# A change to a kernel

A Trainium2 kernel in Tile for eight cores. Each change is traced through the code before it is run; then its result is given, and at the end why.

## The inputs

From the reference program:

~~~python
kernel_name = 'mk_metaformer_d1_conv_nchw768_r4_69ce9d'
~~~

The reference program's inputs, by name, type and shape, before any split over the cores:

~~~text
x: bfloat16 [8, 192, 16, 16]
L0_conv_Wq: bfloat16 [192, 192]
L0_conv_Wk: bfloat16 [192, 192]
L0_conv_Wv: bfloat16 [192, 192]
L0_conv_Wb: bfloat16 [192, 12]
L0_conv_Wo: bfloat16 [192, 192]
L0_ffn_router_w: bfloat16 [192, 8]
L0_ffn_w_gate: bfloat16 [8, 192, 192]
L0_ffn_w_up: bfloat16 [8, 192, 192]
L0_ffn_w_down: bfloat16 [8, 192, 192]
L0_ffn_ws_gate: bfloat16 [192, 768]
L0_ffn_ws_up: bfloat16 [192, 768]
L0_ffn_ws_down: bfloat16 [768, 192]
L0_ffn_sg_w: bfloat16 [192, 1]
L0_ffn_sg_b: bfloat16 [1]
~~~

## The kernel

This version passes the check below.

~~~python
import numpy as np
import ml_dtypes
import concourse.tile as tile
from concourse import mybir, bass
A = mybir.AluOpType
AF = mybir.ActivationFunctionType
BF = mybir.dt.bfloat16
F32 = mybir.dt.float32
I32T = mybir.dt.int32
def input_shard_spec():
    return {"x": (("core_a", "core_b", "hbm"), None, None, None)}
def _constants():
    bf = ml_dtypes.bfloat16
    c = np.zeros((128, 944), np.float32)
    p = np.arange(128)
    c[:, 0:128] = np.eye(128)
    c[:, 128:256] = (p[:, None] // 16) == (p[None] // 16)
    q, j = np.meshgrid(p % 32, np.arange(32), indexing="ij")
    same = (q // 16) == (j // 16)
    quad = (q // 4) == (j // 4)
    c[:, 256:288] = -1.0 * (quad & (q < j))
    c[:, 288:320] = -1.0 * (same & ~quad & (q > j))
    c[:, 320:352] = same & (q <= j)
    c[:, 352:384] = (q == j)
    c[:, 384:400] = (p[:, None] % 16) == np.arange(16)[None]
    c[:, 400] = (p % 32) < 16
    c[:, 401] = (p % 32) >= 16
    for g in range(2):
        for r in range(96):
            c[r, 416 + g * 192 + 2 * r + g] = 1.0
    c[:, 816:944] = (p[:, None] // 32) == (p[None] // 32)
    return c.astype(bf)
def kernel(tc, ins, outs):
    nc = tc.nc
    V, S, G, T = nc.vector, nc.scalar, nc.gpsimd, nc.tensor
    out = outs[0]
    const_d = nc.inline_tensor(_constants(), name="ktab")
    from contextlib import ExitStack
    with tc.sbuf_pool(name="w", bufs=1) as wp, tc.sbuf_pool(name="a", bufs=1) as sb, \
            tc.psum_pool(name="ps", bufs=4) as pp, ExitStack() as late:
        pools = {}
        def bank(dt=F32, n=512, tag="b"):
            pool, bufs = {"b": (pp, 2), "f": (pp, 2), "o": (pools.get("c"), 2), "m": (pools.get("c"), 1), "s": (pools.get("c"), 1)}[tag]
            return pool.tile([128, n], dt, name="bk", tag=tag, bufs=bufs)
        def rsqrt(v, shape, name):
            y = sb.tile(shape, F32, name=name + "_y")
            a = sb.tile(shape, F32, name=name + "_a")
            q = sb.tile(shape, F32, name=name + "_q")
            V.tensor_scalar(y[:].bitcast(I32T), v.bitcast(I32T), -0.5, float(0x5F3759DF), A.mult, A.add)
            if shape[1:] == [1]:
                V.scalar_tensor_tensor(a[:], y[:], v, y[:], A.mult, A.mult)
            else:
                V.tensor_tensor(a[:], y[:], y[:], A.mult)
                V.tensor_tensor(a[:], a[:], v, A.mult)
            V.tensor_scalar(q[:], a[:], 0.375, -1.25, A.mult, A.add)
            V.tensor_tensor(q[:], q[:], a[:], A.mult)
            V.scalar_tensor_tensor(y[:], q[:], 1.875, y[:], A.add, A.mult)
            return y
        x = wp.tile([96, 2, 256], BF, name="x")
        nc.sync.dma_start(out=x[:], in_=ins["x"][0:1].rearrange("o (p g) a b -> p (o g) (a b)", g=2))
        onesC = wp.tile([128, 128], BF, name="onesC")
        V.memset(onesC[:], 1.0 / 256.0)
        wc = wp.tile([96, 2, 588], BF, name="wc")
        def chan(ap):
            return ap.rearrange("(p g) d -> p g d", g=2)
        nc.sync.dma_start(out=wc[:, :, 192:384], in_=chan(ins["L0_conv_Wk"][:, :]))
        nc.sync.dma_start(out=wc[:, :, 0:192], in_=chan(ins["L0_conv_Wq"][:, :]))
        dm = wp.tile([128, 2], F32, name="dm")
        V.memset(dm[:], 0.0)
        S.activation(dm[:], dm[:], AF.Silu)
        kt = wp.tile([128, 944], BF, name="kt")
        nc.gpsimd.dma_start(out=kt[:], in_=const_d[:, :])
        nc.sync.dma_start(out=wc[:, :, 384:396], in_=chan(ins["L0_conv_Wb"][:, :]))
        nc.sync.dma_start(out=wc[:, :, 396:588], in_=chan(ins["L0_conv_Wv"][:, :]))
        wo = wp.tile([128, 2, 192], BF, name="wo")
        nc.sync.dma_start(out=wo[:, 0, :], in_=ins["L0_conv_Wo"][0:128, :])
        nc.sync.dma_start(out=wo[0:64, 1, :], in_=ins["L0_conv_Wo"][128:192, :])
        rw = wp.tile([96, 2, 9], BF, name="rw")
        nc.sync.dma_start(out=rw[:, :, 0:8], in_=chan(ins["L0_ffn_router_w"][:, :]))
        nc.sync.dma_start(out=rw[:, :, 8:9], in_=chan(ins["L0_ffn_sg_w"][:, :]))
        sgb = wp.tile([128, 1], BF, name="sgb")
        nc.sync.dma_start(out=sgb[:], in_=ins["L0_ffn_sg_b"][:].unsqueeze(0).broadcast_to([128, 1]))
        wsg = wp.tile([96, 2, 768], BF, name="wsg")
        nc.sync.dma_start(out=wsg[:], in_=chan(ins["L0_ffn_ws_gate"][:, :]))
        wsu = wp.tile([96, 2, 768], BF, name="wsu")
        nc.sync.dma_start(out=wsu[:], in_=chan(ins["L0_ffn_ws_up"][:, :]))
        wsd = wp.tile([128, 6, 192], BF, name="wsd")
        nc.sync.dma_start(out=wsd[:], in_=ins["L0_ffn_ws_down"][:, :].rearrange("(p i) d -> p i d", i=6))
        wg = wp.tile([96, 2, 8, 192], BF, name="wg")
        wu = wp.tile([96, 2, 8, 192], BF, name="wu")
        for e in range(8):
            nc.sync.dma_start(out=wg[:, :, e, :], in_=ins["L0_ffn_w_gate"][e:e + 1].rearrange("o (p g) d -> p (o g) d", g=2))
            nc.sync.dma_start(out=wu[:, :, e, :], in_=ins["L0_ffn_w_up"][e:e + 1].rearrange("o (p g) d -> p (o g) d", g=2))
        wd = wp.tile([128, 12, 192], BF, name="wd")
        nc.sync.dma_start(out=wd[:], in_=ins["L0_ffn_w_down"][:, :, :].rearrange("e h d -> (e h) d").rearrange("(p i) d -> p i d", i=12))
        ident = kt[:, 0:128]
        bd16 = kt[:, 128:256]
        mNT = kt[:, 256:288]
        mOff = kt[:, 288:320]
        mP = kt[:, 320:352]
        i16 = kt[:, 384:400]
        bd32 = kt[:, 816:944].rearrange("p (q w) -> p q w", q=4)
        def isel(g):
            return kt[0:96, 416 + 192 * g:608 + 192 * g]
        NdX = sb.tile([128, 24, 128], BF, name="NdX")
        MtX = sb.tile([128, 24, 128], BF, name="MtX")
        KP = sb.tile([128, 24, 256], BF, name="KP")
        WU = sb.tile([128, 24, 32], BF, name="WU")
        Ac = sb.tile([128, 2, 256], BF, name="Ac")
        Bc = sb.tile([128, 2, 256], BF, name="Bc")
        Qc = sb.tile([128, 2, 256], BF, name="Qc")
        Oc = sb.tile([128, 2, 256], BF, name="Oc")
        zz = wp.tile([128, 512], BF, name="zz")
        kn = sb.tile([128, 2, 256], BF, name="kn")
        bk = sb.tile([128, 2, 256], BF, name="bk")
        qn = sb.tile([128, 2, 256], BF, name="qn")
        V.memset(NdX[:], 0.0)
        for t_ in (kn, bk, qn):
            G.memset(t_[:, :, 192:256], 0.0)
        G.memset(zz[:], 0.0)
        G.memset(KP[:, :, 128:256], 0.0)
        G.memset(MtX[:], 0.0)
        for t_ in (Ac, Bc, Qc, Oc):
            G.memset(t_[:, :, 192:256], 0.0)
        meo = wp.tile([128, 2], F32, name="meo")
        sbh = sb.tile([128, 1], F32, name="sbh")
        G.tensor_copy(meo[:], kt[:, 400:402])
        G.tensor_scalar(sbh[:], sgb[:], 0.5, None, A.mult)
        pm = bank()
        for g in range(2):
            T.matmul(pm[0:96, 0:256], onesC[0:96, 0:96], x[:, g, :], start=(g == 0), stop=(g == 1))
        xc = sb.tile([96, 2, 256], BF, name="xc")
        sq = sb.tile([96, 2, 256], BF, name="sq")
        pv = bank(tag="f")
        var = sb.tile([128, 2], F32, name="var")
        rh = sb.tile([128, 2], F32, name="rh")
        for hf in range(2):
            t = slice(128 * hf, 128 * hf + 128)
            V.scalar_tensor_tensor(xc[:, :, t], pm[0:96, t].unsqueeze(1).broadcast_to([96, 2, 128]), -256.0 / 192.0, x[:, :, t], A.mult, A.add)
            S.activation(sq[:, :, t], xc[:, :, t], AF.Square)
        for hf in range(2):
            for g in range(2):
                T.matmul(pv[:, hf:hf + 1], sq[:, g, 128 * hf:128 * hf + 128], onesC[0:96, 0:1], start=(g == 0), stop=(g == 1))
        rs_ = []
        for hf in range(2):
            one = slice(hf, hf + 1)
            V.tensor_scalar(var[:, one], pv[:, one], 256.0 / 192.0, 1e-6, A.mult, A.add)
            rs_.append(rsqrt(var[:, one], [128, 1], f"ln1{hf}"))
            V.tensor_scalar(rh[:, one], rs_[hf][:], 0.5, None, A.mult)
        vs = sb.tile([128, 2, 192], BF, name="vs")
        be = sb.tile([128, 2, 12], F32, name="be")
        ck = sb.tile([128, 2, 12], F32, name="ck")
        cv = sb.tile([128, 2, 12], F32, name="cv")
        tt = sb.tile([128, 2, 192], F32, name="tt")
        sqk = sb.tile([128, 2, 2, 192], BF, name="sqk")
        ssq = sb.tile([128, 2, 24], F32, name="ssq")
        R = sb.tile([128, 24, 64], BF, name="R")
        kT = sb.tile([128, 2, 256], BF, name="kT")
        bT = sb.tile([128, 2, 256], BF, name="bT")
        qT = sb.tile([128, 2, 256], BF, name="qT")
        KE = sb.tile([128, 2, 2, 256], BF, name="KE")
        BQ = sb.tile([128, 2, 4, 256], BF, name="BQ")
        def hd(ap):
            return ap.rearrange("p (h d) -> p h d", d=16)
        def bc(ap, n):
            return ap.unsqueeze(2).broadcast_to([128, n, 16])
        b8 = bd16.rearrange("p (c d) -> p c d", c=8)
        def blow(eng, dst, src, n):
            eng.tensor_tensor(dst.rearrange("p u (c d) -> p u c d", c=8), src.unsqueeze(2).broadcast_to([128, n, 8, 16]),
                              b8.unsqueeze(1).broadcast_to([128, n, 8, 16]), A.mult)
        rnq = [None, None]
        zf = [None, None]
        def front():
            qd = pools["q"].tile([128, 4, 512], F32, name="gq", tag="q")
            p1 = [qd[:, hf, :] for hf in range(2)]
            p2 = []
            for hf in range(2):
                t = slice(128 * hf, 128 * hf + 128)
                for g in range(2):
                    T.matmul(p1[hf][:, 0:396], xc[:, g, t], wc[:, g, 0:396], start=(g == 0), stop=(g == 1))
            for hf in range(2):
                t = slice(128 * hf, 128 * hf + 128)
                b = bank(tag="f")
                p2.append(b)
                for g in range(2):
                    T.matmul(b[:, 0:192], xc[:, g, t], wc[:, g, 396:588], start=(g == 0), stop=(g == 1))
                for g in range(2):
                    T.matmul(b[:, 192:384], xc[:, g, t], isel(g), start=(g == 0), stop=(g == 1))
            for hf in range(2):
                S.activation(kn[:, hf, 0:192], p1[hf][:, 192:384], AF.Silu, scale=rs_[hf][:, 0:1])
                S.activation(be[:, hf, :], p1[hf][:, 384:396], AF.Tanh, scale=rh[:, hf:hf + 1])
            for hf in range(2):
                S.activation(qn[:, hf, 0:192], p1[hf][:, 0:192], AF.Silu, scale=rs_[hf][:, 0:1])
            return p2
        def squares(hf, w):
            src = (qn, kn)[w]
            c = slice(12 * w, 12 * w + 12)
            V.tensor_tensor(sqk[:, hf, w], src[:, hf, 0:192], src[:, hf, 0:192], A.mult)
            V.tensor_reduce(ssq[:, hf, c], hd(sqk[:, hf, w]), mybir.AxisListType.X, A.add)
            V.tensor_scalar(ssq[:, hf, c], ssq[:, hf, c], 1e-6, None, A.add)
        Nc = sb.tile([128, 24, 32], BF, name="Nc")
        Pc = sb.tile([128, 24, 32], BF, name="Pc")
        Pr = sb.tile([128, 24, 32], BF, name="Pr")
        Mc = sb.tile([128, 24, 32], BF, name="Mc")
        Mt = sb.tile([128, 24, 32], BF, name="Mt")
        Z = [sb.tile([128, 24, 64], BF, name=f"Z{i}") for i in range(3)]
        Y = [sb.tile([128, 24, 32], BF, name=f"Y{i}") for i in range(2)]
        def spread(dst, src, u, engs):
            for r in range(4):
                s = slice(32 * r, 32 * r + 32)
                e = engs[r]
                (e.copy if e is S else e.tensor_copy)(dst[s, u, 32 * r:32 * r + 32], src[s, u, :])
        def half(hf, p2):
            u = slice(12 * hf, 12 * hf + 12)
            z = bank(BF, 1024, tag="b")
            def turn(src, o):
                for ab in range(2):
                    T.transpose(z[:, o + 128 * ab:o + 128 * ab + 128], src[:, hf, 128 * ab:128 * ab + 128], ident)
                return z[:, o:o + 256]
            squares(hf, 1)
            V.tensor_scalar(be[:, hf, :], be[:, hf, :], 0.5, 0.5, A.mult, A.add)
            zk = turn(kn, 0)
            yield 1.0
            V.reciprocal(ck[:, hf, :], ssq[:, hf, 12:24])
            V.tensor_tensor(ck[:, hf, :], ck[:, hf, :], be[:, hf, :], A.mult)
            V.tensor_tensor(hd(bk[:, hf, 0:192]), hd(kn[:, hf, 0:192]), bc(ck[:, hf, :], 12), A.mult)
            zb = turn(bk, 512)
            S.copy(kT[:, hf], zk)
            yield 0.3
            zq = turn(qn, 256)
            S.copy(qT[:, hf], zq)
            for e in range(2):
                S.activation(KE[:, hf, e, :], zk, AF.Copy, scale=meo[:, e:e + 1])
            S.activation(vs[:, hf, :], p2[hf][:, 0:192], AF.Silu, scale=rs_[hf][:, 0:1])
            rnk = rsqrt(ssq[:, hf, 12:24], [128, 12], f"l2k{hf}")
            G.tensor_copy(R[:, u, 32:48], hd(bk[:, hf, 0:192]))
            for e in range(2):
                G.tensor_scalar(BQ[:, hf, 2 + e, :], qT[:, hf], meo[:, e:e + 1], None, A.mult)
            yield 0.5
            V.tensor_copy(bT[:, hf], zb)
            for e in range(2):
                V.tensor_scalar(BQ[:, hf, e, :], bT[:, hf], meo[:, e:e + 1], None, A.mult)
            V.tensor_tensor(cv[:, hf, :], be[:, hf, :], rnk[:], A.mult)
            G.tensor_tensor(R[:, u, 48:64], hd(vs[:, hf, :]), bc(cv[:, hf, :], 12), A.mult)
            yield 0.6
            q = pools["q"].tile([128, 4, 512], F32, name="gq", tag="q")
            for w in range(2):
                lt, rt = (kT, BQ) if w == 0 else (bT, KE)
                n = 4 if w == 0 else 2
                for ab in range(2):
                    for r in range(4):
                        t = slice(128 * ab + 32 * r, 128 * ab + 32 * r + 32)
                        for p in range(4 - 2 * ab):
                            s = slice(32 * p, 32 * p + 32)
                            c0 = 192 * ab + 128 * w
                            T.matmul(q[32 * r:32 * r + 32, p, c0:c0 + 32 * n].rearrange("p (e t) -> p e t", e=n), lt[s, hf, t], rt[s, hf, :, t], start=True, stop=True)
            parts = [(0, 4, 0, 8), (1, 2, 8, 12)]
            def pair(ap):
                return ap.rearrange("p (a h) w -> p a h w", h=2)
            def evac(dst, c0, m):
                for ab, np_, u0, u1 in parts:
                    v = q[:, 0:np_, 192 * ab + c0:192 * ab + c0 + 64].rearrange("p a (h w) -> p a h w", h=2)
                    d = pair(dst[:, 12 * hf + u0:12 * hf + u1])
                    if m is None:
                        S.copy(d, v)
                    else:
                        V.tensor_tensor(d, v, m.unsqueeze(1).unsqueeze(1).broadcast_to([128, np_, 2, 32]), A.mult)
            evac(Nc, 0, mNT)
            spread(NdX, Nc, u, (V, S, V, S))
            evac(R[:, :, 0:32], 128, mOff)
            evac(Pr, 64, None)
            S.activation(tt[:, hf, :], p2[hf][:, 192:384], AF.Copy, scale=rs_[hf][:, 0:1])
            blow(G, KP[:, u, 0:128], hd(kn[:, hf, 0:192]), 12)
            G.tensor_tensor(Pc[:, u, :], Pr[:, u, :], mP.unsqueeze(1).broadcast_to([128, 12, 32]), A.mult)
            spread(KP[:, :, 128:256], Pc, u, (G, G, G, G))
            yield 1.7
        def solve(hf):
            tg = "bf"[hf]
            first = slice(12 * hf, 12 * hf + 6)
            def level(lhs, rhs, add, w, dsts):
                for p in range(2):
                    u0 = 12 * hf + 6 * p
                    b = bank(tag=tg)
                    bv = b[:, 0:6 * w].rearrange("p (u w) -> p u w", u=6)
                    if p == 0:
                        T.matmul(bv, ident, add(slice(u0, u0 + 6)), start=True, stop=False, skip_group_check=True)
                    for u in range(6):
                        T.matmul(b[:, w * u:w * u + w], lhs[:, u0 + u, :], rhs(u0 + u), start=(p == 1), stop=(p == 1 or u == 5), skip_group_check=True)
                    uu = slice(u0, u0 + 6)
                    for dst, c0, c1 in dsts:
                        if p:
                            V.tensor_tensor(dst[:, uu], bv[:, :, c0:c1], add(uu)[:, :, c0:c1], A.add)
                        else:
                            S.copy(dst[:, uu], bv[:, :, c0:c1])
                    yield 0.6
            cur = R
            for it in range(3):
                yield from level(NdX, lambda u, c=cur: c[:, u, :], lambda uu: R[:, uu, :], 64,
                      [(Z[it][:], 0, 64)] if it < 2 else [(Mc[:], 0, 32), (Z[2][:, :, 32:64], 32, 64)])
                cur = Z[it]
            Yd = Z[2]
            squares(hf, 0)
            rnq[hf] = rsqrt(ssq[:, hf, 0:12], [128, 12], f"l2q{hf}")
            u = slice(12 * hf, 12 * hf + 12)
            V.transpose(Mt[:, u, :].rearrange("p u w -> p (u w)"), Mc[:, u, :].rearrange("p u w -> p (u w)"))
            spread(MtX, Mt, u, (V, S, V, V))
            yield 1.2
            for it in range(3):
                yield from level(MtX, lambda u, k=it: Yd[:, u, 32:64] if k == 0 else Y[k - 1][:, u, :], lambda uu: Yd[:, uu, 32:64], 32,
                      [((Y[it] if it < 2 else WU)[:], 0, 32)])
        AT = sb.tile([128, 2, 256], BF, name="AT")
        AX = sb.tile([128, 2, 8, 2, 128], BF, name="AX")
        Qt = sb.tile([128, 2, 2, 128], BF, name="Qt")
        BT = sb.tile([128, 2, 8, 2, 32], BF, name="BT")
        BB = sb.tile([128, 2, 8, 2, 32], BF, name="BB")
        bos = [None, None]
        def trans(hf):
            tg = "bf"[hf]
            ps = []
            for w in range(2):
                b = bank(tag=tg)
                for u in range(12):
                    T.matmul(b[:, 32 * u:32 * u + 32], KP[:, 12 * hf + u, 128 * w:128 * w + 128], WU[:, 12 * hf + u, :], start=True, stop=True)
                ps.append(b[:, 0:384].rearrange("p (u w d) -> p u w d", w=2, d=16))
                yield 0.6
            kw, pw = ps
            z = bank(BF, 1024, tag="m")
            bo = bank(tag="o")
            def turn(src, o):
                for ab in range(2):
                    T.transpose(z[:, o + 128 * ab:o + 128 * ab + 128], src[:, hf, 128 * ab:128 * ab + 128], ident)
            V.tensor_tensor(hd(Ac[:, hf, 0:192]), i16.unsqueeze(1).broadcast_to([128, 12, 16]), kw[:, :, 0, :], A.subtract)
            S.copy(hd(Bc[:, hf, 0:192]), kw[:, :, 1, :])
            turn(Ac, 0)
            turn(Bc, 256)
            yield 0.8
            V.tensor_copy(AT[:, hf], z[:, 0:256])
            def byc(ap):
                return ap.rearrange("p (a c w) -> p c a w", a=2, c=8)
            for h in range(2):
                S.activation(BT[:, hf, :, :, 16 * h:16 * h + 16], byc(z[:, 256:512]), AF.Copy, scale=meo[:, h:h + 1])
            V.transpose(BB[:, hf].rearrange("p c a w -> p (c a w)"), BT[:, hf].rearrange("p c a w -> p (c a w)"))
            for c0, c1 in ((0, 3), (3, 8)):
                for ab in range(2):
                    blow(V, AX[:, hf, c0:c1, ab], AT[:, hf, 128 * ab + 16 * c0:128 * ab + 16 * c1].rearrange("p (c w) -> p c w", w=16), c1 - c0)
            yield 0.8
            V.tensor_tensor(hd(Qc[:, hf, 0:192]), hd(qn[:, hf, 0:192]), pw[:, :, 0, :], A.subtract)
            V.tensor_tensor(hd(Oc[:, hf, 0:192]), pw[:, :, 1, :], bc(rnq[hf][:], 12), A.mult)
            G.tensor_tensor(hd(Qc[:, hf, 0:192]), hd(Qc[:, hf, 0:192]), bc(rnq[hf][:], 12), A.mult)
            yield 0.8
            turn(Qc, 512)
            S.copy(Qt[:, hf], z[:, 512:768].rearrange("p (a t) -> p a t", a=2))
            for ab in range(2):
                T.matmul(bo[:, 128 * ab:128 * ab + 128], Oc[:, hf, 128 * ab:128 * ab + 128], ident, start=(ab == 0), stop=False, skip_group_check=True)
            bos[hf] = bo
        ST = [None, BB[:, 0, 0]]
        def outputs(c, bo):
            hf, k = c // 8, c % 8
            sx = sb.tile([128, 2, 128], BF, name=f"SX{c}")
            (V if c == 15 else G).tensor_tensor(sx[:].rearrange("p a (q w) -> p a q w", q=4), ST[c].unsqueeze(2).broadcast_to([128, 2, 4, 32]),
                                                bd32.unsqueeze(1).broadcast_to([128, 2, 4, 32]), A.mult)
            for ab in range(2):
                m = 128 - 64 * ab
                o = 128 * ab + 16 * k
                T.matmul(bo[0:m, o:o + 16], sx[:, ab, 0:m], Qt[:, hf, ab, 16 * k:16 * k + 16], start=False, stop=True, skip_group_check=True)
        def step(c):
            hf, k = c // 8, c % 8
            b = bank(tag="s")
            for ab in range(2):
                T.matmul(b[:, 32 * ab:32 * ab + 32], AX[:, hf, k, ab, :], ST[c][:, ab, :], start=True, stop=True)
            nx = sb.tile([128, 2, 32], BF, name=f"S{c + 1}")
            V.tensor_tensor(nx[:], b[:, 0:64].rearrange("p (a w) -> p a w", a=2), BB[:, hf, k], A.add)
            ST.append(nx[:])
        oT = sb.tile([128, 2, 2, 128], BF, name="oT")
        x1 = sb.tile([128, 2, 192], F32, name="x1")
        x1b = sb.tile([128, 2, 192], BF, name="x1b")
        tn = sb.tile([128, 2, 192], BF, name="tn")
        st = sb.tile([128, 2, 6], F32, name="st")
        mv = sb.tile([128, 2, 2], F32, name="mv")
        v2 = sb.tile([128, 2], F32, name="v2")
        t2 = sb.tile([96, 2, 2, 128], BF, name="t2")
        m8 = sb.tile([128, 2, 8], F32, name="m8")
        ng = sb.tile([128, 2], F32, name="ng")
        th = sb.tile([128, 2, 8], F32, name="th")
        ta = sb.tile([128, 2], F32, name="ta")
        mk = sb.tile([128, 2, 8], F32, name="mk")
        ga = sb.tile([128, 2, 8, 16], BF, name="ga")
        al = sb.tile([128, 2], BF, name="al")
        gm = sb.tile([128, 2, 2, 128], BF, name="gm")
        def post(hf, bo):
            t = slice(128 * hf, 128 * hf + 128)
            one = slice(hf, hf + 1)
            S.copy(oT[:, hf], bo[:, 0:256].rearrange("p (a t) -> p a t", a=2))
            b1 = bank(tag="f")
            y = b1[:, 0:192]
            for g in range(2):
                T.matmul(y, x[:, g, t], isel(g), start=(g == 0), stop=False)
            T.matmul(y, oT[:, hf, 0, :], wo[:, 0, :], start=False, stop=False)
            T.matmul(y, oT[0:64, hf, 1, :], wo[0:64, 1, :], start=False, stop=True)
            V.tensor_tensor(x1[:, hf, :], y, tt[:, hf, :], A.add)
            V.bn_stats(st[:, hf, :], x1[:, hf, :])
            V.bn_aggr(mv[:, hf, :], st[:, hf, :])
            V.tensor_scalar(v2[:, one], mv[:, hf, 1:2], 1e-5, None, A.add)
            r2 = rsqrt(v2[:, one], [128, 1], f"ln2{hf}")
            V.tensor_scalar(tn[:, hf, :], x1[:, hf, :], mv[:, hf, 0:1], r2[:, 0:1], A.subtract, A.mult)
            bt = bank(BF, 1024, tag="f")
            for g in range(2):
                T.transpose(bt[0:96, 128 * g:128 * g + 128], tn[:, hf, g::2], ident)
            V.tensor_copy(t2[:, hf], bt[0:96, 0:256].rearrange("p (g t) -> p g t", g=2))
            S.copy(x1b[:, hf, :], x1[:, hf, :])
            bl = bank(tag="f")
            for g in range(2):
                T.matmul(bl[:, 0:9], t2[:, hf, g, :], rw[:, g, :], start=(g == 0), stop=(g == 1))
            V.max(m8[:, hf, :], bl[:, 0:8])
            S.activation(ta[:, one], bl[:, 8:9], AF.Tanh, bias=sbh[:, 0:1], scale=0.5)
            V.tensor_scalar(ng[:, one], m8[:, hf, 0:1], m8[:, hf, 1:2], -0.5, A.add, A.mult)
            S.activation(th[:, hf, :], bl[:, 0:8], AF.Tanh, bias=ng[:, one])
            V.tensor_scalar(al[:, one], ta[:, one], 0.5, 0.5, A.mult, A.add)
            V.tensor_scalar(ta[:, one], ta[:, one], -0.25, 0.25, A.mult, A.add)
            V.tensor_scalar(mk[:, hf, :], bl[:, 0:8], m8[:, hf, 1:2], ta[:, one], A.is_ge, A.mult)
            V.scalar_tensor_tensor(ga[:, hf], th[:, hf, :].unsqueeze(2).broadcast_to([128, 8, 16]), 1.0,
                                   mk[:, hf, :].unsqueeze(2).broadcast_to([128, 8, 16]), A.add, A.mult)
            bg = bank(tag="f")
            T.matmul(bg[:, 0:128], ga[:, hf].rearrange("p e q -> p (e q)"), ident, start=True, stop=True)
            T.matmul(bg[:, 128:256], al[:, one].broadcast_to([128, 128]), ident, start=True, stop=True)
            V.tensor_copy(gm[:, hf], bg[:, 0:256].rearrange("p (a t) -> p a t", a=2))
        wgf = wg[:].rearrange("p g e h -> p g (e h)")
        wuf = wu[:].rearrange("p g e h -> p g (e h)")
        jobs = [("s", i) for i in range(0, 6, 2)] + [("r", i) for i in range(0, 12, 2)]
        fin = sb.tile([96, 2, 2, 128], BF, name="fin")
        every = sb.tile([96, 2, 8, 256], BF, name="every")
        def ffn(hf):
            po = bank(tag="o")
            T.matmul(po[0:96, 0:256], ident[:, 0:96], zz[:, 0:256], start=True, stop=False, skip_group_check=True)
            for g in range(2):
                T.matmul(po[0:96, 128 * g:128 * g + 128], x1b[:, hf, g::2], ident, start=False, stop=False, skip_group_check=True)
            hs = []
            def up(n):
                kind, i0 = jobs[n]
                b = bank(tag="bbm"[n % 3] if hf == 0 else "bfbfms"[n % 6])
                step_ = 6 if kind == "s" else 12
                for j, w_ in enumerate((wsg[:], wsu[:]) if kind == "s" else (wgf, wuf)):
                    for k in range(2):
                        for g in range(2):
                            T.matmul(b[:, 256 * j + 128 * k:256 * j + 128 * k + 128], w_[:, g, i0 + k::step_], t2[:, hf, g, :], start=(g == 0), stop=(g == 1))
                bv = b[:].rearrange("p (j a t) -> p j a t", j=2, a=2)
                s_ = sb.tile([128, 2, 128], BF, name=f"sg{hf}_{n}")
                h_ = sb.tile([128, 2, 128], BF, name=f"h{hf}_{n}")
                S.activation(s_[:], bv[:, 0], AF.Silu)
                V.tensor_tensor(s_[:], bv[:, 1], s_[:], A.mult)
                V.tensor_tensor(h_[:], s_[:], gm[:, hf, 1 if kind == "s" else 0, :].unsqueeze(1).broadcast_to([128, 2, 128]), A.mult)
                hs.append(h_)
            def down(n):
                kind, i0 = jobs[n]
                w_ = wsd if kind == "s" else wd
                for k in range(2):
                    for g in range(2):
                        T.matmul(po[0:96, 128 * g:128 * g + 128], w_[:, i0 + k, g::2], hs[n][:, k, :], start=False,
                                 stop=(n == len(jobs) - 1 and k == 1), skip_group_check=True)
            for n in range(len(jobs) + 2):
                if n < len(jobs):
                    up(n)
                if n >= 2:
                    down(n - 2)
            S.copy(fin[:, hf], po[0:96, 0:256].rearrange("p (g t) -> p g t", g=2))
            with tc.collective(replica_groups=[list(range(8))], shared_outs=[every[:, hf]], sems=1) as cc:
                (recv,) = cc.sems
                cc.remote_dma_broadcast_einops(every[:, hf], fin[:, hf].rearrange("p g t -> p (g t)"), remote_sem=recv, repeat="R p f -> S p R f")
                cc.wait_inc(recv, 16, acquire=[every[:, hf]])
            for g in range(2):
                (nc.sync, nc.scalar)[g].dma_start(out=out[:, :, :, :].rearrange("r (p g) a b -> p r g (a b)", g=2)[:, :, g, 128 * hf:128 * hf + 128],
                              in_=every[:, hf, :, 128 * g:128 * g + 128])
        def merge(*streams):
            live = [[t0, k, g] for k, (t0, g) in enumerate(streams)]
            while live:
                live.sort(key=lambda e: (e[0], e[1]))
                e = live[0]
                try:
                    e[0] += next(e[2])
                except StopIteration:
                    live.remove(e)
        def local(hf, p2):
            yield from half(hf, p2)
            if hf:
                early.close()
                pools["c"] = late.enter_context(tc.psum_pool(name="pc", bufs=1))
            yield from solve(hf)
        def chain(hf):
            yield from trans(hf)
            for c in range(max(8 * hf, 1), 8 * hf + 8):
                if c == 15:
                    outputs(c, bos[hf])
                    continue
                step(c)
                yield 0.55
                outputs(c, bos[hf])
                yield 0.05
        early = ExitStack()
        pools["q"] = early.enter_context(tc.psum_pool(name="pq", bufs=1))
        ET = mybir.EngineType
        with tc.manual_schedule(engines={ET.PE, ET.Activation, ET.DVE}):
            p2 = front()
            merge((10.6, local(0, p2)), (11.6, local(1, p2)))
            merge((0, chain(0)))
            merge((0, chain(1)))
        post(0, bos[0])
        post(1, bos[1])
        ffn(0)
        ffn(1)
~~~

## The check

Each version is built for the chip and then run in the instruction-level simulator with its race detector on. The run must end, and the outputs must be finite and agree with the reference within bounds. A version can fail by a data race, a semaphore race, a deadlock, NaN or inf, wrong values, a read of memory that it has not written, or a refusal by the build. The simulator fills memory that was never written with NaN and refuses most reads of bytes that still belong to an earlier tile. Tile gives a tile its slot at its first write; tiles of one tag take their slots in the order in which the code first writes them, while other ready work may be reordered; a deadlock over slots is found when the kernel is built. The race detector takes semaphore waits and drains, with what follows from them, as order. Queue order serves between TensorE's matmuls and transposes, except in the row-tile case below; on another engine it does not order a compute instruction's write after an earlier compute instruction's read, whatever the distance. It also counts as data races, when nothing orders them, two engines on one PSUM bank and 32-partition quadrant, reads included; two matmuls from different row tiles of one tiling mode into one bank and quadrant; and two Pool instructions in which different Q7 cores both read or both write the same 16 partitions, the cores being counted from each operand's start partition. A wait on an engine's compute instruction covers its earlier compute instructions. Most reads of SBUF or PSUM bytes last written under another tensor's name are refused, padding included.

## Change 1, to the kernel above

~~~diff
--- before.py
+++ after.py
@@ -132,15 +132,17 @@
         xc = sb.tile([96, 2, 256], BF, name="xc")
         sq = sb.tile([96, 2, 256], BF, name="sq")
         pv = bank(tag="f")
+        ET = mybir.EngineType
         var = sb.tile([128, 2], F32, name="var")
         rh = sb.tile([128, 2], F32, name="rh")
         for hf in range(2):
             t = slice(128 * hf, 128 * hf + 128)
             V.scalar_tensor_tensor(xc[:, :, t], pm[0:96, t].unsqueeze(1).broadcast_to([96, 2, 128]), -256.0 / 192.0, x[:, :, t], A.mult, A.add)
             S.activation(sq[:, :, t], xc[:, :, t], AF.Square)
+        last = [None]
         for hf in range(2):
             for g in range(2):
-                T.matmul(pv[:, hf:hf + 1], sq[:, g, 128 * hf:128 * hf + 128], onesC[0:96, 0:1], start=(g == 0), stop=(g == 1))
+                last[0] = T.matmul(pv[:, hf:hf + 1], sq[:, g, 128 * hf:128 * hf + 128], onesC[0:96, 0:1], start=(g == 0), stop=(g == 1))
         rs_ = []
         for hf in range(2):
             one = slice(hf, hf + 1)
@@ -171,6 +173,8 @@
         rnq = [None, None]
         zf = [None, None]
         def front():
+            later = tc.issue_after(last[0].ins)
+            later.__enter__()
             qd = pools["q"].tile([128, 4, 512], F32, name="gq", tag="q")
             p1 = [qd[:, hf, :] for hf in range(2)]
             p2 = []
@@ -178,6 +182,7 @@
                 t = slice(128 * hf, 128 * hf + 128)
                 for g in range(2):
                     T.matmul(p1[hf][:, 0:396], xc[:, g, t], wc[:, g, 0:396], start=(g == 0), stop=(g == 1))
+            later.__exit__(None, None, None)
             for hf in range(2):
                 t = slice(128 * hf, 128 * hf + 128)
                 b = bank(tag="f")
@@ -235,7 +240,7 @@
             rnk = rsqrt(ssq[:, hf, 12:24], [128, 12], f"l2k{hf}")
             G.tensor_copy(R[:, u, 32:48], hd(bk[:, hf, 0:192]))
             for e in range(2):
-                G.tensor_scalar(BQ[:, hf, 2 + e, :], qT[:, hf], meo[:, e:e + 1], None, A.mult)
+                V.tensor_scalar(BQ[:, hf, 2 + e, :], qT[:, hf], meo[:, e:e + 1], None, A.mult)
             yield 0.5
             V.tensor_copy(bT[:, hf], zb)
             for e in range(2):
@@ -269,6 +274,8 @@
             spread(NdX, Nc, u, (V, S, V, S))
             evac(R[:, :, 0:32], 128, mOff)
             evac(Pr, 64, None)
+            squares(hf, 0)
+            rnq[hf] = rsqrt(ssq[:, hf, 0:12], [128, 12], f"l2q{hf}")
             S.activation(tt[:, hf, :], p2[hf][:, 192:384], AF.Copy, scale=rs_[hf][:, 0:1])
             blow(G, KP[:, u, 0:128], hd(kn[:, hf, 0:192]), 12)
             G.tensor_tensor(Pc[:, u, :], Pr[:, u, :], mP.unsqueeze(1).broadcast_to([128, 12, 32]), A.mult)
@@ -276,38 +283,38 @@
             yield 1.7
         def solve(hf):
             tg = "bf"[hf]
-            first = slice(12 * hf, 12 * hf + 6)
-            def level(lhs, rhs, add, w, dsts):
+            def level(lhs, rhs, add, w, dsts, gap):
                 for p in range(2):
+                    pe = hf == 1 and p == 0
                     u0 = 12 * hf + 6 * p
+                    uu = slice(u0, u0 + 6)
                     b = bank(tag=tg)
                     bv = b[:, 0:6 * w].rearrange("p (u w) -> p u w", u=6)
-                    if p == 0:
-                        T.matmul(bv, ident, add(slice(u0, u0 + 6)), start=True, stop=False, skip_group_check=True)
+                    if pe:
+                        T.matmul(bv, ident, add(uu), start=True, stop=False, skip_group_check=True)
                     for u in range(6):
-                        T.matmul(b[:, w * u:w * u + w], lhs[:, u0 + u, :], rhs(u0 + u), start=(p == 1), stop=(p == 1 or u == 5), skip_group_check=True)
-                    uu = slice(u0, u0 + 6)
+                        T.matmul(b[:, w * u:w * u + w], lhs[:, u0 + u, :], rhs(u0 + u), start=not pe, stop=(not pe or u == 5), skip_group_check=True)
+                    yield 0.5 * gap
                     for dst, c0, c1 in dsts:
-                        if p:
+                        if pe:
+                            S.copy(dst[:, uu], bv[:, :, c0:c1])
+                        else:
                             V.tensor_tensor(dst[:, uu], bv[:, :, c0:c1], add(uu)[:, :, c0:c1], A.add)
-                        else:
-                            S.copy(dst[:, uu], bv[:, :, c0:c1])
-                    yield 0.6
             cur = R
             for it in range(3):
                 yield from level(NdX, lambda u, c=cur: c[:, u, :], lambda uu: R[:, uu, :], 64,
-                      [(Z[it][:], 0, 64)] if it < 2 else [(Mc[:], 0, 32), (Z[2][:, :, 32:64], 32, 64)])
+                      [(Z[it][:], 0, 64)] if it < 2 else [(Mc[:], 0, 32), (Z[2][:, :, 32:64], 32, 64)], 1.15)
                 cur = Z[it]
+            yield 0.3
             Yd = Z[2]
-            squares(hf, 0)
-            rnq[hf] = rsqrt(ssq[:, hf, 0:12], [128, 12], f"l2q{hf}")
             u = slice(12 * hf, 12 * hf + 12)
             V.transpose(Mt[:, u, :].rearrange("p u w -> p (u w)"), Mc[:, u, :].rearrange("p u w -> p (u w)"))
-            spread(MtX, Mt, u, (V, S, V, V))
-            yield 1.2
+            yield 0.4
+            spread(MtX, Mt, u, (V, S, V, S))
+            yield 0.7
             for it in range(3):
                 yield from level(MtX, lambda u, k=it: Yd[:, u, 32:64] if k == 0 else Y[k - 1][:, u, :], lambda uu: Yd[:, uu, 32:64], 32,
-                      [((Y[it] if it < 2 else WU)[:], 0, 32)])
+                      [((Y[it] if it < 2 else WU)[:], 0, 32)], 0.9)
         AT = sb.tile([128, 2, 256], BF, name="AT")
         AX = sb.tile([128, 2, 8, 2, 128], BF, name="AX")
         Qt = sb.tile([128, 2, 2, 128], BF, name="Qt")
@@ -317,52 +324,64 @@
         def trans(hf):
             tg = "bf"[hf]
             ps = []
-            for w in range(2):
+            z = bank(BF, 1024, tag="m")
+            bo = bank(tag="o")
+            def local_products(w):
                 b = bank(tag=tg)
                 for u in range(12):
                     T.matmul(b[:, 32 * u:32 * u + 32], KP[:, 12 * hf + u, 128 * w:128 * w + 128], WU[:, 12 * hf + u, :], start=True, stop=True)
-                ps.append(b[:, 0:384].rearrange("p (u w d) -> p u w d", w=2, d=16))
-                yield 0.6
-            kw, pw = ps
-            z = bank(BF, 1024, tag="m")
-            bo = bank(tag="o")
+                return b[:, 0:384].rearrange("p (u w d) -> p u w d", w=2, d=16)
             def turn(src, o):
                 for ab in range(2):
                     T.transpose(z[:, o + 128 * ab:o + 128 * ab + 128], src[:, hf, 128 * ab:128 * ab + 128], ident)
+            def byc(ap):
+                return ap.rearrange("p (a c w) -> p c a w", a=2, c=8)
+            kw = local_products(0)
+            yield 0.9
             V.tensor_tensor(hd(Ac[:, hf, 0:192]), i16.unsqueeze(1).broadcast_to([128, 12, 16]), kw[:, :, 0, :], A.subtract)
             S.copy(hd(Bc[:, hf, 0:192]), kw[:, :, 1, :])
+            yield 0.4
+            turn(Bc, 256)
             turn(Ac, 0)
-            turn(Bc, 256)
-            yield 0.8
-            V.tensor_copy(AT[:, hf], z[:, 0:256])
-            def byc(ap):
-                return ap.rearrange("p (a c w) -> p c a w", a=2, c=8)
+            pw = local_products(1)
+            yield 0.3
             for h in range(2):
                 S.activation(BT[:, hf, :, :, 16 * h:16 * h + 16], byc(z[:, 256:512]), AF.Copy, scale=meo[:, h:h + 1])
-            V.transpose(BB[:, hf].rearrange("p c a w -> p (c a w)"), BT[:, hf].rearrange("p c a w -> p (c a w)"))
-            for c0, c1 in ((0, 3), (3, 8)):
+            V.tensor_copy(AT[:, hf], z[:, 0:256])
+            def expand(c0, c1):
                 for ab in range(2):
                     blow(V, AX[:, hf, c0:c1, ab], AT[:, hf, 128 * ab + 16 * c0:128 * ab + 16 * c1].rearrange("p (c w) -> p c w", w=16), c1 - c0)
-            yield 0.8
+            expand(0, 3)
+            V.transpose(BB[:, hf].rearrange("p c a w -> p (c a w)"), BT[:, hf].rearrange("p c a w -> p (c a w)"))
+            bos[hf] = bo
+            yield 1.4
+            if hf == 0:
+                starts.append(1)
+            expand(3, 5)
+            yield 0.5
+            expand(5, 8)
+            yield 0.5
             V.tensor_tensor(hd(Qc[:, hf, 0:192]), hd(qn[:, hf, 0:192]), pw[:, :, 0, :], A.subtract)
+            G.tensor_tensor(hd(Qc[:, hf, 0:192]), hd(Qc[:, hf, 0:192]), bc(rnq[hf][:], 12), A.mult)
+            yield 0.5
             V.tensor_tensor(hd(Oc[:, hf, 0:192]), pw[:, :, 1, :], bc(rnq[hf][:], 12), A.mult)
-            G.tensor_tensor(hd(Qc[:, hf, 0:192]), hd(Qc[:, hf, 0:192]), bc(rnq[hf][:], 12), A.mult)
-            yield 0.8
+            yield 0.5
+            for ab in range(2):
+                T.matmul(bo[:, 128 * ab:128 * ab + 128], Oc[:, hf, 128 * ab:128 * ab + 128], ident, start=(ab == 0), stop=False, skip_group_check=True)
             turn(Qc, 512)
             S.copy(Qt[:, hf], z[:, 512:768].rearrange("p (a t) -> p a t", a=2))
-            for ab in range(2):
-                T.matmul(bo[:, 128 * ab:128 * ab + 128], Oc[:, hf, 128 * ab:128 * ab + 128], ident, start=(ab == 0), stop=False, skip_group_check=True)
-            bos[hf] = bo
         ST = [None, BB[:, 0, 0]]
-        def outputs(c, bo):
+        SX = {}
+        def widen(c, e):
+            SX[c] = sb.tile([128, 2, 128], BF, name=f"SX{c}")
+            e.tensor_tensor(SX[c][:].rearrange("p a (q w) -> p a q w", q=4), ST[c].unsqueeze(2).broadcast_to([128, 2, 4, 32]),
+                            bd32.unsqueeze(1).broadcast_to([128, 2, 4, 32]), A.mult)
+        def outputs(c):
             hf, k = c // 8, c % 8
-            sx = sb.tile([128, 2, 128], BF, name=f"SX{c}")
-            (V if c == 15 else G).tensor_tensor(sx[:].rearrange("p a (q w) -> p a q w", q=4), ST[c].unsqueeze(2).broadcast_to([128, 2, 4, 32]),
-                                                bd32.unsqueeze(1).broadcast_to([128, 2, 4, 32]), A.mult)
             for ab in range(2):
                 m = 128 - 64 * ab
                 o = 128 * ab + 16 * k
-                T.matmul(bo[0:m, o:o + 16], sx[:, ab, 0:m], Qt[:, hf, ab, 16 * k:16 * k + 16], start=False, stop=True, skip_group_check=True)
+                T.matmul(bos[hf][0:m, o:o + 16], SX[c][:, ab, 0:m], Qt[:, hf, ab, 16 * k:16 * k + 16], start=False, stop=True, skip_group_check=True)
         def step(c):
             hf, k = c // 8, c % 8
             b = bank(tag="s")
@@ -387,50 +406,65 @@
         ga = sb.tile([128, 2, 8, 16], BF, name="ga")
         al = sb.tile([128, 2], BF, name="al")
         gm = sb.tile([128, 2, 2, 128], BF, name="gm")
-        def post(hf, bo):
+        def post(hf):
             t = slice(128 * hf, 128 * hf + 128)
             one = slice(hf, hf + 1)
-            S.copy(oT[:, hf], bo[:, 0:256].rearrange("p (a t) -> p a t", a=2))
+            bo = bos[hf]
             b1 = bank(tag="f")
             y = b1[:, 0:192]
             for g in range(2):
                 T.matmul(y, x[:, g, t], isel(g), start=(g == 0), stop=False)
+            S.copy(oT[:, hf], bo[:, 0:256].rearrange("p (a t) -> p a t", a=2))
+            yield 0.5
             T.matmul(y, oT[:, hf, 0, :], wo[:, 0, :], start=False, stop=False)
             T.matmul(y, oT[0:64, hf, 1, :], wo[0:64, 1, :], start=False, stop=True)
+            yield 0.6
             V.tensor_tensor(x1[:, hf, :], y, tt[:, hf, :], A.add)
             V.bn_stats(st[:, hf, :], x1[:, hf, :])
             V.bn_aggr(mv[:, hf, :], st[:, hf, :])
             V.tensor_scalar(v2[:, one], mv[:, hf, 1:2], 1e-5, None, A.add)
+            S.copy(x1b[:, hf, :], x1[:, hf, :])
+            yield 0.8
             r2 = rsqrt(v2[:, one], [128, 1], f"ln2{hf}")
+            yield 0.7
             V.tensor_scalar(tn[:, hf, :], x1[:, hf, :], mv[:, hf, 0:1], r2[:, 0:1], A.subtract, A.mult)
+            yield 0.4
             bt = bank(BF, 1024, tag="f")
             for g in range(2):
                 T.transpose(bt[0:96, 128 * g:128 * g + 128], tn[:, hf, g::2], ident)
+            yield 0.4
             V.tensor_copy(t2[:, hf], bt[0:96, 0:256].rearrange("p (g t) -> p g t", g=2))
-            S.copy(x1b[:, hf, :], x1[:, hf, :])
+            ready[hf] = 1
+            yield 0.35
             bl = bank(tag="f")
             for g in range(2):
                 T.matmul(bl[:, 0:9], t2[:, hf, g, :], rw[:, g, :], start=(g == 0), stop=(g == 1))
+            yield 0.3
             V.max(m8[:, hf, :], bl[:, 0:8])
             S.activation(ta[:, one], bl[:, 8:9], AF.Tanh, bias=sbh[:, 0:1], scale=0.5)
             V.tensor_scalar(ng[:, one], m8[:, hf, 0:1], m8[:, hf, 1:2], -0.5, A.add, A.mult)
             S.activation(th[:, hf, :], bl[:, 0:8], AF.Tanh, bias=ng[:, one])
+            yield 0.5
             V.tensor_scalar(al[:, one], ta[:, one], 0.5, 0.5, A.mult, A.add)
             V.tensor_scalar(ta[:, one], ta[:, one], -0.25, 0.25, A.mult, A.add)
             V.tensor_scalar(mk[:, hf, :], bl[:, 0:8], m8[:, hf, 1:2], ta[:, one], A.is_ge, A.mult)
             V.scalar_tensor_tensor(ga[:, hf], th[:, hf, :].unsqueeze(2).broadcast_to([128, 8, 16]), 1.0,
                                    mk[:, hf, :].unsqueeze(2).broadcast_to([128, 8, 16]), A.add, A.mult)
+            yield 0.7
             bg = bank(tag="f")
             T.matmul(bg[:, 0:128], ga[:, hf].rearrange("p e q -> p (e q)"), ident, start=True, stop=True)
             T.matmul(bg[:, 128:256], al[:, one].broadcast_to([128, 128]), ident, start=True, stop=True)
+            yield 0.4
             V.tensor_copy(gm[:, hf], bg[:, 0:256].rearrange("p (a t) -> p a t", a=2))
         wgf = wg[:].rearrange("p g e h -> p g (e h)")
         wuf = wu[:].rearrange("p g e h -> p g (e h)")
         jobs = [("s", i) for i in range(0, 6, 2)] + [("r", i) for i in range(0, 12, 2)]
         fin = sb.tile([96, 2, 2, 128], BF, name="fin")
         every = sb.tile([96, 2, 8, 256], BF, name="every")
+        pos = [None, None]
         def ffn(hf):
             po = bank(tag="o")
+            pos[hf] = po
             T.matmul(po[0:96, 0:256], ident[:, 0:96], zz[:, 0:256], start=True, stop=False, skip_group_check=True)
             for g in range(2):
                 T.matmul(po[0:96, 128 * g:128 * g + 128], x1b[:, hf, g::2], ident, start=False, stop=False, skip_group_check=True)
@@ -443,6 +477,7 @@
                     for k in range(2):
                         for g in range(2):
                             T.matmul(b[:, 256 * j + 128 * k:256 * j + 128 * k + 128], w_[:, g, i0 + k::step_], t2[:, hf, g, :], start=(g == 0), stop=(g == 1))
+                        yield 0.18
                 bv = b[:].rearrange("p (j a t) -> p j a t", j=2, a=2)
                 s_ = sb.tile([128, 2, 128], BF, name=f"sg{hf}_{n}")
                 h_ = sb.tile([128, 2, 128], BF, name=f"h{hf}_{n}")
@@ -459,9 +494,12 @@
                                  stop=(n == len(jobs) - 1 and k == 1), skip_group_check=True)
             for n in range(len(jobs) + 2):
                 if n < len(jobs):
-                    up(n)
+                    yield from up(n)
                 if n >= 2:
                     down(n - 2)
+                    yield 0.35
+        def finish(hf):
+            po = pos[hf]
             S.copy(fin[:, hf], po[0:96, 0:256].rearrange("p (g t) -> p g t", g=2))
             with tc.collective(replica_groups=[list(range(8))], shared_outs=[every[:, hf]], sems=1) as cc:
                 (recv,) = cc.sems
@@ -485,25 +523,48 @@
                 early.close()
                 pools["c"] = late.enter_context(tc.psum_pool(name="pc", bufs=1))
             yield from solve(hf)
-        def chain(hf):
-            yield from trans(hf)
-            for c in range(max(8 * hf, 1), 8 * hf + 8):
-                if c == 15:
-                    outputs(c, bos[hf])
-                    continue
-                step(c)
+        starts = []
+        done = [0]
+        def wait(cond):
+            while not cond():
+                yield 0.05
+        def recur():
+            for c in range(1, 16):
+                if c == 8:
+                    yield from wait(lambda: bos[1] is not None)
+                if c < 15:
+                    step(c)
+                if c != 8 or True:
+                    widen(c, V if c == 15 else G)
                 yield 0.55
-                outputs(c, bos[hf])
-                yield 0.05
+                for k in ([c - 2] if c < 15 else [13, 14, 15]):
+                    if k >= 1:
+                        outputs(k)
+                        done[0] = k
+        def first():
+            yield from solve(0)
+            yield from trans(0)
+            yield from recur()
+        def second():
+            yield from solve(1)
+            yield from trans(1)
+        def tail(hf):
+            yield from wait(lambda: done[0] >= 8 * hf + 7)
+            yield from post(hf)
+        ready = [0, 0]
+        def dense(hf):
+            yield from wait(lambda: ready[hf])
+            yield from ffn(hf)
         early = ExitStack()
         pools["q"] = early.enter_context(tc.psum_pool(name="pq", bufs=1))
-        ET = mybir.EngineType
+        p2 = front()
+        for g_ in (half(0, p2), half(1, p2)):
+            for _ in g_:
+                pass
+        early.close()
+        pools["c"] = late.enter_context(tc.psum_pool(name="pc", bufs=1))
         with tc.manual_schedule(engines={ET.PE, ET.Activation, ET.DVE}):
-            p2 = front()
-            merge((10.6, local(0, p2)), (11.6, local(1, p2)))
-            merge((0, chain(0)))
-            merge((0, chain(1)))
-        post(0, bos[0])
-        post(1, bos[1])
-        ffn(0)
-        ffn(1)
+            merge((0, first()), (1.5, second()), (0, tail(0)), (0, tail(1)), (0, dense(0)))
+            merge((0, dense(1)))
+        finish(0)
+        finish(1)
~~~

### Trace

1. Hunks in order.
 - `ET` moves up, and `last[0]` keeps the final `pv` matmul.
 - `front` puts an `issue_after` block around the first product matmuls (`gq`, tag `q`).
 - The `BQ[:, hf, 2 + e, :]` scaling moves from Pool to Vector.
 - `squares(hf, 0)` and the `l2q` rsqrt move from `solve` into `half`.
 - `level` gains `gap`. Its identity-matmul path now serves only hf 1, p 0, and it yields between the matmuls and the evacuation.
 - `trans` allocates `z` (tag `m`) and `bo` (tag `o`) first. Its order changes, it yields more often, and it sets `bos[hf]` early.
 - `outputs` splits into `widen` and `outputs`.
 - `post` and `ffn` become generators, and `finish` holds the collective.
 - The driver runs `front` and `half` outside the manual schedule, then merges `first`, `second`, `tail(0)`, `tail(1)`, `dense(0)`, and afterwards `dense(1)`.

2. `issue_after(last[0].ins)`: does the edge close a cycle? The edges run from the `gq` matmuls back to a `pv` matmul, which needs only `sq` and `onesC`. Neither depends on `gq`. Acyclic.

3. `V.tensor_scalar(BQ[:, hf, 2 + e, :], qT[:, hf], meo[:, e:e + 1], None, A.mult)`: all operands are SBUF, and the fp32 [128,1] scalar starts at partition 0, as does the input. `qT` is written by `S.copy(qT[:, hf], zq)` above it. Legal, and ordered by Tile's tracking.

4. Moved `squares(hf, 0)`: it reads `qn[:, hf, 0:192]`, written in `front` by Silu. `ssq[:, hf, 0:12]` is written by the reduce before rsqrt reads it. `rnq[hf]` is set before `trans` reads it, because both halves are exhausted before the merge.

5. Early slots. `gq` has one slot and three tiles in sequence: front, half 0, half 1. The front tile is read by Silu and Tanh before half 0's `q` is written. Half 0's `q` is read by its `evac` calls. None of these readers needs a later `gq`. Tag `f` has two slots: `pv`, `p2[0]`, `p2[1]`, the third waiting for the `var` reads. Tag `b` holds `pm`, then z of half 0, then z of half 1. `early.close()` precedes `pc`, so `pp` 4 + `pc` 2+1+1 = 8 banks.

6. `level`: for hf 0, and for p 1, every matmul has `start=True, stop=True` and V adds `add(uu)`. For hf 1, p 0, the identity matmul opens the bank, the six follow with start False, and S copies. A `start=True` clears bits over the whole bank, but each column group is written by one matmul, so nothing is lost. With the yield between matmuls and evacuation, the other stream uses the other tag. Each stream holds at most one un-evacuated bank of its tag. Values hold.

7. Merge times for `solve`. One solve is 3 levels × 2 × 0.575 = 3.45, then 0.3 + 0.4 + 0.7 = 1.4, then 3 × 2 × 0.45 = 2.7, in all 7.55. `first` starts at 0 and `second` at 1.5. `merge` always advances the stream of smallest time, so `trans(0)` begins at 7.55 and `trans(1)` at 9.05. `tail` and `dense` are only polling then.

8. Tracing `trans(0)` on that clock:
 - 7.55: `local_products(0)`.
 - 8.45: Ac, Bc.
 - 8.85: `turn(Bc, 256)`, `turn(Ac, 0)`, `local_products(1)`. This is the first write of z0 in tag `m`.
 - 9.15: BT, AT, `expand(0, 3)`, BB, and `bos[0] = bo`.
 - 10.55: `expand(3, 5)`.
 - 11.05: `expand(5, 8)`.
 - 11.55: Qc.
 - 12.05: Oc.
 - 12.55: the Oc matmuls, `turn(Qc, 512)`, and the `Qt` copy from z0.
 The last accessors of z0 are therefore traced at 12.55.

9. Tracing `trans(1)`:
 - 9.05: `local_products(0)`.
 - 9.95: Ac, Bc.
 - 10.35: `turn(Bc, 256)` into z1.
 Question: can z1 have a slot at 10.35? The table line gives `"m": (pools.get("c"), 1)`, a single slot, and z0 still holds it. The slot is freed by a release that depends on all accessors of z0, including `turn(Qc, 512)` and `S.copy(Qt[:, hf], z[:, 512:768]...)`, both traced at 12.55.

10. Could PE run the z0 transposes first? The whole merge lies in `with tc.manual_schedule(engines={ET.PE, ET.Activation, ET.DVE})`, whose engines keep the traced order; the hand-timed streams exist for that. On PE, z1's `turn(Bc, 256)` at 10.35 stands ahead of z0's `turn(Qc, 512)` at 12.55. The first waits for the release of z0; the release waits for the second, which sits behind the first. That is a cycle.

11. Is there a gate that would delay `trans(1)`? `starts.append(1)` is executed in `trans(0)`, but no printed line reads `starts`. `second()` is `yield from solve(1)` followed directly by `yield from trans(1)`. The margin is 12.55 against 10.35, so neither a tie nor rounding can flip it. In the earlier version `merge((0, chain(0)))` finished before `chain(1)`, so all z0 accessors preceded z1.

12. Tag `o`: bo0, bo1, then po0 as third. bo0's last reader is the `oT` copy in `post(0)`, which precedes `ready[0]`, the gate of `dense(0)`. po1 is traced in the second merge, after bo1's `oT` copy in `tail(1)`. No cycle there.

13. `bos[1]` is published before the Oc matmuls open its bank. Would `outputs(8)` come first? `recur` begins at 12.55 and reaches c = 8 at 12.55 + 7 × 0.55 = 16.4, while `trans(1)` would end at 14.05. The opening matmul with start=True is traced first.

14. `outputs` lag: at c, chunk c − 2 is emitted, and c = 15 emits 13, 14, 15. Chunks 1 to 15 are each emitted once, and `SX[k]` exists by then. `done` reaches 7 after `outputs(7)`, so `tail(0)` reads a complete bo0. `finish` follows both `ffn` merges and reads `pos[hf]`.

15. `dense(0)` uses tag `m` for n = 2, 5, 8, after `ready[0]`, so after both `trans`. Its b tiles follow `trans(0)`'s. In the first merge tag `f` is shared by `post(0)`, `post(1)`, `solve(1)` and `trans(1)`; each `post` tile is read before that stream's next one, with up to two streams live on two slots. A further collision there would be second to step 10.

16. Weighing: arithmetic, operands and initialisation hold where traced. The one-slot `m` tile needs a release that lies behind it on the ordered PE queue, on every schedule that keeps the manual order. The builder should meet this slot cycle before any simulation. What remains uncertain is whether the manual schedule lets a PE instruction overtake. The forecast is a deadlock over tag `m`.

Verdict before the run: it deadlocks (chance of passing: 6 in 100).

### Result

The version deadlocked.

~~~text
concourse.bass_interp.DeadlockException: Deadlock detected!
Tile bk_764 (needed by I-787, InstMatmult from kernel.py::336) is waiting for a slot of tag 'm' of pool 'pc' (bufs=1); all of that tag's slots are held by bk_704.
If the tiles on a line above must be live at the same time, raise bufs= for their tag or give some of them another tag.
Core 0, ins I-788, InstMatmult from kernel.py::336 deadlocked waiting for instruction I-787, InstMatmult from kernel.py::336 to start in instruction I-788
Core 0, ins I-789, InstMatmult from kernel.py::336 deadlocked waiting for instruction I-788, InstMatmult from kernel.py::336 to start in instruction I-789
Core 0, ins I-792, InstMatmult from kernel.py::332 deadlocked waiting for instruction I-790, InstMatmult from kernel.py::336 to start in instruction I-792
Core 0, ins I-793, InstMatmult from kernel.py::332 deadlocked waiting for instruction I-792, InstMatmult from kernel.py::332 to start in instruction I-793
Core 0, ins I-794, InstMatmult from kernel.py::332 deadlocked waiting for instruction I-793, InstMatmult from kernel.py::332 to start in instruction I-794
Core 0, ins I-794, InstMatmult from kernel.py::332 deadlocked waiting for instruction I-792, InstMatmult from kernels/tile_own_0
~~~

## Trying a fix

Steps 8 to 11 found it: bk_764 is z1 and bk_704 is z0 in the one slot of tag 'm'; I-787 is z1's first transpose in turn(Bc, 256), waiting for z0's later-traced accessors. Unlike raising bufs= beyond eight full banks, delaying that transpose breaks the cycle.

~~~diff
--- before.py
+++ after.py
@@ -342,4 +342,6 @@
             S.copy(hd(Bc[:, hf, 0:192]), kw[:, :, 1, :])
             yield 0.4
+            if hf == 1:
+                yield from wait(lambda: starts)
             turn(Bc, 256)
             turn(Ac, 0)
@@ -356,6 +358,4 @@
             bos[hf] = bo
             yield 1.4
-            if hf == 0:
-                starts.append(1)
             expand(3, 5)
             yield 0.5
@@ -371,4 +371,5 @@
             turn(Qc, 512)
             S.copy(Qt[:, hf], z[:, 512:768].rearrange("p (a t) -> p a t", a=2))
+            starts.append(1)
         ST = [None, BB[:, 0, 0]]
         SX = {}
~~~

The list starts fills only after z0's Qt copy at 12.55, so z1's transposes follow by about 12.6. trans(1) then opens bo1 near 16.3, before outputs(8) near 18.05. Post(0) starts near 17.5, after tag f's trans(1) tiles; the two post streams need at most two f slots. Dense(0) takes m near 20.9. The remaining risk is a race or value fault that the early deadlock hid. Chance of passing: 83 in 100.

The patched version read memory that it had not written, or went out of bounds.

~~~text
concourse.bass_interp.WorkerFailure: Worker process crashed during simulation: 1 (exit code 1), 2 (exit code 1), 3 (exit code 1), 4 (exit code 1), 5 (exit code 1), 6 (exit code 1), 7 (exit code 1), 8 (exit code 1)
Worker 1 raised RuntimeError: Attempt to read data for sbuf tensor gm_257 (id: 87) accessed memory that's uninitialized
(The other workers' errors are in this exception's `raised`, and on stderr.)
~~~

### A second try, on top of the first

The first cause held: the slot deadlock is gone, and a fault it hid shows. The message names gm, the gate tile. post(0) starts near 17.5 and sets ready[0] at 20.9, after t2 but before gm. dense(0) then traces ffn(0): four yields of 0.18 put the h_ multiply of job 0, which reads gm[:, 0], at 21.62, and jobs 1 and 2 follow at 22.34 and 23.06. post(0) writes gm only 2.25 after ready[0], at 23.15. Tracked dependencies follow the traced order, so no read waits for a write traced later. Change 1 caused this by placing ready[hf] = 1 early. The flag has to cover every input of ffn. Setting it after V.tensor_copy(gm[:, hf], ...) covers x1b, t2 and gm together. Half 1 takes the same order, though the separate merge already protects it.

~~~diff
--- before.py
+++ after.py
@@ -436,5 +436,4 @@
             yield 0.4
             V.tensor_copy(t2[:, hf], bt[0:96, 0:256].rearrange("p (g t) -> p g t", g=2))
-            ready[hf] = 1
             yield 0.35
             bl = bank(tag="f")
@@ -458,4 +457,5 @@
             yield 0.4
             V.tensor_copy(gm[:, hf], bg[:, 0:256].rearrange("p (a t) -> p a t", a=2))
+            ready[hf] = 1
         wgf = wg[:].rearrange("p g e h -> p g (e h)")
         wuf = wu[:].rearrange("p g e h -> p g (e h)")
~~~

Every gm read in ffn(0) is now traced after its write near 23.15. Dense(0) still runs beside post(1), which starts near 20.8 and takes new tiles only of tag f, while dense(0) uses b, m and o. Half 0 has left those slots by then, and z1 was last read near 16.3. The other tiles recounted are written before their reads. A race or wrong value that the crash hid remains possible. Chance of passing: 88 in 100.

The patched version passed the check.

The run confirms both repairs together under the check; the patched version was not run on a chip. It cures both faults, but with more order than the second needs: only the `h_` multiply reads `gm`, while the `up` matmuls could still start on `t2`. That gives up the traced overlap of `dense(0)` with the last 2.25 of `post(0)`. A wait before `h_` would be narrower. The first repair moves z1's transposes from 10.35 to about 12.6. One time in the first try was wrong: `dense(0)` started near 20.9 on tag `b` and took `m` only for job 2, near 22.34.

## Why change 1 failed

The deciding rule comes from the code and the first message: a slot is released only after every accessor of its tile, and `manual_schedule` keeps the traced order on PE. A first write on PE therefore cannot start when an accessor whose end must release its slot is itself on PE behind it, or depends on an instruction that is. Before the change, `merge((0, chain(0)))` ended before `chain(1)` was traced, so all of z0's accessors came first.

The second run adds the rule for `gm`: a read waits only for writes traced before it. Earlier, `post(0)` and `post(1)` were plain calls that finished before `ffn(0)`, so `gm` was always written first.

On a chip. The build stops while the instructions are being ordered, so no program exists and nothing reaches a chip.

The trace in hindsight. The forecast of a deadlock over tag `m` was right. Steps 8 to 10 decided it, and step 11 closed the gate doubt, since nothing printed there reads `starts`. The recounted times agree. The result also settles step 16's doubt whether a PE instruction may overtake: it did not.

Step 16's statement that initialisation holds where traced left out the `gm` read. The deadlock hid it until the first try's run. That try's forecast named a race or a wrong value as the remaining risk and did not foresee an uninitialised read.

To carry over. When two generator streams are interleaved under a fixed engine order, compare the trace time of each tile's first write with the last accessor of the earlier tile whose slot it needs; with a single-slot tag that is the tile just before. Also check that the write of each buffer is traced before its first read in the other stream, behind a gate such as `ready` where one is needed.
